# Two-layer graph network with residual layernorms: slot reuse rule for the streamed adjacency tiles

A Trainium2 kernel in raw Bass, reviewed for correctness before it was run.

## The reference

~~~python
import numpy as np
import jax
import jax.numpy as jnp
def _softmax(x, axis=-1):
    return jax.nn.softmax(x, axis=axis)
def _gelu(x):
    return jax.nn.gelu(x, approximate=True)
def _silu(x):
    return jax.nn.silu(x)
def _sigmoid(x):
    return jax.nn.sigmoid(x)
def _layernorm(x, axis=-1, eps=1e-05):
    m = jnp.mean(x, axis=axis, keepdims=True)
    v = jnp.var(x, axis=axis, keepdims=True)
    return (x - m) / jnp.sqrt(v + eps)
def _scatter_add(tgt, idx, src, axis=0):
    return tgt.at[idx].add(src)
def _segment_sum(src, seg, n):
    return jax.ops.segment_sum(src, seg, n)
kernel_name = 'mk_adj_resnorm_d2_adj_r2_c3e8ef'
def setup_inputs(seed: int=0):
    np.random.seed(seed)
    _w = jnp.asarray
    def _rec_inputs():
        import jax
        import jax.numpy as jnp
        _gk = jax.random.key(seed)
        x = -0.000929 + 1 * jax.random.normal(jax.random.fold_in(_gk, 1), (8192, 128), jnp.float32)
        _a = jax.random.bernoulli(jax.random.fold_in(_gk, 2), 0.000244141, (8192, 8192))
        _a = jnp.logical_or(_a, jnp.swapaxes(_a, -1, -2))
        _a = jnp.logical_or(_a, jnp.eye(8192, dtype=bool))
        _af = _a.astype(jnp.float32)
        _af = _af * jax.random.uniform(jax.random.fold_in(_gk, 3), (8192, 8192), jnp.float32, 0.05, 1)
        adj = _af
        return (x, adj)
    x, adj = _rec_inputs()
    def _L0_gnn_setup():
        import jax, jax.numpy as jnp
        import numpy as np
        OVERFLOW_MARGIN = 1e-08
        N, D, OUT = (4096, 128, 128)
        key = jax.random.key(seed)
        k1, k2, k3 = jax.random.split(key, 3)
        values = jax.random.normal(k1, (N, D), dtype=jnp.float32)
        adjacency = jax.random.uniform(k2, (N, N), dtype=jnp.float32)
        W = jax.random.normal(k3, (D, OUT), dtype=jnp.float32) * 0.05
        b = jnp.zeros((OUT,), dtype=jnp.float32)
        return {'values': values, 'adjacency': adjacency, 'W': W, 'b': b}
    _L0_gnn_all = _L0_gnn_setup()
    _L0_gnn_in = {k: v for k, v in _L0_gnn_all.items() if k in ('W', 'b')}
    del _L0_gnn_all
    def _L1_gnn_setup():
        import jax, jax.numpy as jnp
        import numpy as np
        N = 8192
        C = 128
        F = 128
        key = jax.random.key(seed)
        k1, k2, k3, k4 = jax.random.split(key, 4)
        X = jax.random.normal(k1, (N, C), dtype=jnp.float32)
        adj = jax.random.uniform(k2, (N, N), dtype=jnp.float32)
        W = jax.random.normal(k3, (C, F), dtype=jnp.float32) * 0.05
        b = jax.random.normal(k4, (F,), dtype=jnp.float32) * 0.05
        return {'X': X, 'adj': adj, 'W': W, 'b': b}
    _L1_gnn_all = _L1_gnn_setup()
    _L1_gnn_in = {k: v for k, v in _L1_gnn_all.items() if k in ('W', 'b')}
    del _L1_gnn_all
    return {'x': x, 'adj': adj, 'L0_gnn_W': _L0_gnn_in['W'], 'L0_gnn_b': _L0_gnn_in['b'], 'L1_gnn_W': _L1_gnn_in['W'], 'L1_gnn_b': _L1_gnn_in['b']}
def reference(x, adj, L0_gnn_W, L0_gnn_b, L1_gnn_W, L1_gnn_b):
    import jax
    import jax.numpy as jnp
    def _L0_gnn_ref(values, adjacency, W, b):
        import jax, jax.numpy as jnp
        import numpy as np
        OVERFLOW_MARGIN = 1e-08
        N, D, OUT = (4096, 128, 128)
        fc_sc = values @ W + b
        d = jnp.sum(adjacency, axis=1)
        d_inv_sqrt = 1.0 / (jnp.sqrt(d) + OVERFLOW_MARGIN)
        laplacian = adjacency * d_inv_sqrt[:, None] * d_inv_sqrt[None, :]
        return laplacian @ fc_sc
    def _L1_gnn_ref(X, adj, W, b):
        import jax, jax.numpy as jnp
        import numpy as np
        N = 8192
        C = 128
        F = 128
        adj_hat = adj + jnp.eye(adj.shape[0], dtype=adj.dtype)
        d_inv_sqrt = 1.0 / jnp.sqrt(jnp.sum(adj_hat, axis=1))
        adj_norm = adj_hat * d_inv_sqrt[:, None] * d_inv_sqrt[None, :]
        out = adj_norm @ (X @ W) + b
        return jax.nn.relu(out)
    x = _layernorm(x + _L0_gnn_ref(x, adj, L0_gnn_W, L0_gnn_b), axis=-1)
    x = _layernorm(x + _L1_gnn_ref(x, adj, L1_gnn_W, L1_gnn_b), axis=-1)
    return x
_drawn_inputs = setup_inputs
def setup_inputs(seed=0):
    import zlib
    import numpy as np
    out = dict(_drawn_inputs(seed))
    spreads = {'L0_gnn_b': (0.0, 0.1)}
    factors = {}
    for name, (base, spread) in spreads.items():
        noise = np.random.default_rng([zlib.crc32(name.encode()), seed]).standard_normal(out[name].shape)
        drawn = base * np.exp(spread * noise) if base else spread * noise
        out[name] = jnp.asarray(drawn.astype(out[name].dtype))
    for name, factor in factors.items():
        out[name] = (out[name] * factor).astype(out[name].dtype)
    return out
~~~

## The kernel before

This version deadlocked:

~~~text
DeadlockException: Deadlock detected!
simulate(): machine quiescent with 22 timeline(s) still parked — deadlock:
  core 0 I-1280: parked on SemWait { wait: SyncWait { sync_type: semaphore, id: 147, ant_name: Some("x1_ready"), wait_mode: sem_ge_imm, wait_value: Some(1), wait_reg: None }, receive_overhead_ns: 8 }
  core 0 I-1386: parked on DeviceAcquire { device: Engine { engine: PE, component: WAIT_STAGE }, role: OTHER, parts: DeviceParts { mask: 65535, mode: 0 } }
  core 0 I-1386: parked on SemWait { wait: SyncWait { sync_type: semaphore, id: 132, ant_name: Some("row_folded"), wait_mode: sem_ge_imm, wait_value: Some(1), wait_reg: None }, receive_overhead_ns: 29 }
  core 0 I-1387: parked on DeviceAcquire { device: Engine { engine: PE, component: WAIT_STAGE }, role: OTHER, parts: DeviceParts { mask: 65535, mode: 0 } }
  core 0 I-1388: parked on DeviceAcquire { device: Engine { engine: PE, component: WAIT_STAGE }, role: OTHER, parts: DeviceParts { mask: 65535, mode: 0 } }
  core 0 I-1389: parked on DeviceAcquire { device: Engine { engine: PE, component: WAIT_STAGE }, role: OTHER, parts: DeviceParts { mask: 65535, mode: 0 } }
  core 0 I-1391: parked on DeviceAcquire { device: Engine { engine: PE, component: WAIT_STAGE }, role: OTHER, parts: DeviceParts { mask: 65535, mode: 0 } }
  core 0 I-5052: parked on SemWait { wait: SyncWait { sync_type: semaphore, id: 136, ant_name: Some("deg_ready"), wait_mode: sem_ge_imm, wait_value: Some(1), wait_reg: None }, receive_overhead_ns: 8 }
[cut]
~~~

~~~python
from contextlib import ExitStack
import concourse.bass as bass
from concourse import mybir
P = 128
N = 8192
T = 512
Q = T // P
NB = N // T
TILE = Q * T
NEAR = 3
OWN_SLOTS = 10
LENT_SLOTS = 4
BANKS = 6
DEFER = 2
ALU = mybir.AluOpType
ACT = mybir.ActivationFunctionType
AX = mybir.AxisListType
F32 = mybir.dt.float32
def plan():
    loads = [(1, i, j) for i in range(NB) for j in range(NB)]
    loads += [(2, i, j) for i in reversed(range(NB - 1)) for j in reversed(range(i + 1, NB))]
    loads += [(3, i, j) for i in reversed(range(NB)) for j in reversed(range(i + 1))]
    number = {key: n for n, key in enumerate(loads)}
    steps = []
    def product(layer, sweep, i, j):
        steps.append(("product", layer, number[(sweep, i, j)], i, j))
    def scaled(i):
        for k in range(min(NEAR, i) + 1):
            product(0, 1, i - k, i)
    for i in range(NB):
        for j in range(i):
            if j == min(DEFER, i - 1):
                scaled(i - 1)
            product(0, 1, i, j)
        steps += [("features0", i), ("degree", i)]
    scaled(NB - 1)
    for sweep, i, j in loads[NB * NB:]:
        if sweep == 2 and j > i + NEAR:
            product(0, sweep, i, j)
        product(1, sweep, i, j)
    last0 = {}
    last1 = {}
    count = 0
    for s in steps:
        if s[0] == "product":
            (last0 if s[1] == 0 else last1)[s[3]] = count
            if s[1] == 1:
                last1.setdefault(("need", s[4]), count)
            count += 1
    before = {}
    turn0 = -1
    for i in reversed(range(NB)):
        need = last1[("need", i)]
        turn0 = min(max(last0[i] + 2, turn0 + 2), need)
        before.setdefault(turn0, []).append(("turn0", i))
        before.setdefault(min(turn0 + 2, need), []).append(("turn1", i))
        before.setdefault(min(turn0 + 3, need), []).append(("features1", i))
    for i in range(NB):
        before.setdefault(last1[i] + 2, []).append(("turn_out", i))
    out = []
    count = 0
    for s in steps:
        if s[0] == "product":
            out += before.pop(count, [])
            count += 1
        out.append(s)
    for at in sorted(before):
        out += before[at]
    return loads, out
def place(loads, steps):
    last_step = [-1] * len(loads)
    free_at = list(range(len(loads)))
    newest = 0
    unit = 0
    for s in steps:
        if s[0] == "product":
            newest = max(newest, s[2])
            free_at[s[2]] = newest
            last_step[s[2]] = unit
            unit += 1
    slots = OWN_SLOTS + LENT_SLOTS
    holds = [None] * slots
    slot_of, before = [], []
    for n, (sweep, _, _) in enumerate(loads):
        usable = range(slots if sweep == 1 else OWN_SLOTS)
        s = min(usable, key=lambda s: (-1 if holds[s] is None else free_at[holds[s]], s))
        assert holds[s] is None or free_at[holds[s]] < n
        slot_of.append(s)
        before.append(holds[s])
        holds[s] = n
    return slot_of, before, last_step
def groups(steps):
    first, last, kind_of = {}, {}, []
    unit = 0
    for s in steps:
        if s[0] == "product":
            _, layer, load, i, j = s
            g = (("early0" if j <= i + NEAR else "late0") if layer == 0 else ("right1" if j > i else "left1"), i)
            first.setdefault(g, unit)
            last[g] = unit
            kind_of.append(g)
            unit += 1
    bank, turn = {}, {}
    ends = [-1] * BANKS
    used = [0] * BANKS
    for g in sorted(first, key=lambda g: first[g]):
        b = min(range(BANKS), key=lambda b: ends[b])
        assert ends[b] < first[g]
        bank[g], turn[g] = b, used[b]
        ends[b] = last[g]
        used[b] += 1
    return kind_of, first, last, bank, turn
def gnn_kernel(
    nc: bass.Bass,
    x_rows: bass.AP,
    x_cols: bass.AP,
    adj_tiles: bass.AP,
    w0: bass.AP,
    b0: bass.AP,
    w1: bass.AP,
    b1: bass.AP,
    out: bass.AP,
    x1_rows: bass.AP,
):
    loads, steps = plan()
    slot_of, held_before, last_product = place(loads, steps)
    group_of, first, last, bank_of, bank_turn = groups(steps)
    SLOTS = OWN_SLOTS + LENT_SLOTS
    with ExitStack() as ctx:
        def sb(name, shape):
            return ctx.enter_context(nc.sbuf_tensor(name, shape, F32))
        def sem(name):
            return ctx.enter_context(nc.semaphore(name))
        sums_t = sb("sums_t", [P, NB, T])
        feat0 = sb("feat0", [P, NB * Q, P])
        feat1 = sb("feat1", [P, NB * Q, P])
        own = sb("own", [P, OWN_SLOTS, TILE])
        lent = feat1[:, :, :].rearrange("p (s a) f -> p s (a f)", s=LENT_SLOTS)
        scratch = sb("scratch", [P, 8 * T])
        run = scratch[:, 0:TILE]
        rowsum = scratch[:, 4 * T:5 * T]
        x_t = scratch[:, 5 * T:7 * T].rearrange("p (r n) -> p r n", r=2)
        biased = scratch[:, 7 * T:8 * T].rearrange("p (q f) -> p q f", q=Q)
        y_t = scratch[:, 0:2 * T].rearrange("p (r n) -> p r n", r=2)
        z = scratch[:, 2 * T:3 * T].rearrange("p (q f) -> p q f", q=Q)
        x1_back = scratch[:, 3 * T:5 * T].rearrange("p (r q f) -> p r q f", r=2, q=Q)
        o = scratch[:, 5 * T:7 * T].rearrange("p (r q f) -> p r q f", r=2, q=Q)
        x_in = sb("x_in", [P, 2, Q, P])
        h = sb("h", [P, Q, P])
        x1 = sb("x1", [P, Q, P])
        x1_t = sb("x1_t", [P, T])
        w0_sb = sb("w0_sb", [P, P])
        w1_sb = sb("w1_sb", [P, P])
        b0_sb = sb("b0_sb", [P, P])
        b1_sb = sb("b1_sb", [P, P])
        ident = sb("ident", [P, P])
        ones = sb("ones", [P, 1])
        scale = sb("scale", [P, NB, 2, Q])
        deg = sb("deg", [P, 2, Q])
        root = sb("root", [P, 2, Q])
        inv = sb("inv", [P, 2, Q])
        margin = sb("margin", [P, 2, Q])
        stats = sb("stats", [P, Q, 6])
        moments = sb("moments", [P, Q, 2])
        var = sb("var", [P, Q])
        sdev = sb("sdev", [P, Q])
        rstd = sb("rstd", [P, Q])
        def tile(n, q):
            s = slot_of[n]
            return (own[:, s, q * T:(q + 1) * T] if s < OWN_SLOTS
                    else lent[:, s - OWN_SLOTS, q * T:(q + 1) * T])
        def whole(n):
            s = slot_of[n]
            return own[:, s, :] if s < OWN_SLOTS else lent[:, s - OWN_SLOTS, :]
        acc = [ctx.enter_context(nc.psum_tensor(f"acc{b}", [P, T], F32)) for b in range(BANKS)]
        turned = ctx.enter_context(nc.psum_tensor("turned", [P, T], F32))
        mixed = ctx.enter_context(nc.psum_tensor("mixed", [P, T], F32))
        turned_q = turned[:, :].rearrange("p (q f) -> p q f", q=Q)
        mixed_q = mixed[:, :].rearrange("p (q f) -> p q f", q=Q)
        tile_landed = [sem(f"tile_landed{s}") for s in range(SLOTS)]
        bank_emptied = [sem(f"bank_emptied{b}") for b in range(BANKS)]
        const_landed = sem("const_landed")
        x_t_landed = [sem(f"x_t_landed{r}") for r in range(2)]
        x_landed = [sem(f"x_landed{r}") for r in range(2)]
        x1_back_landed = [sem(f"x1_back_landed{r}") for r in range(2)]
        zeroed = sem("zeroed")
        ident_ready = sem("ident_ready")
        consts_ready = sem("consts_ready")
        products_done = sem("products_done")
        tile_summed = sem("tile_summed")
        row_folded = sem("row_folded")
        mixed0_done = sem("mixed0_done")
        mixed0_used = sem("mixed0_used")
        degree_done = sem("degree_done")
        deg_ready = sem("deg_ready")
        root_ready = sem("root_ready")
        scale_ready = sem("scale_ready")
        feat0_ready = sem("feat0_ready")
        sums0_ready = sem("sums0_ready")
        late_sums0_ready = sem("late_sums0_ready")
        sums1_ready = sem("sums1_ready")
        turn0_done = sem("turn0_done")
        h_ready = sem("h_ready")
        var_ready = sem("var_ready")
        sdev_ready = sem("sdev_ready")
        x1_ready = sem("x1_ready")
        turn1_done = sem("turn1_done")
        x1_t_ready = sem("x1_t_ready")
        mixed1_done = sem("mixed1_done")
        feat1_ready = sem("feat1_ready")
        x1_stored = sem("x1_stored")
        y_t_ready = sem("y_t_ready")
        turn_out_done = sem("turn_out_done")
        z_ready = sem("z_ready")
        out_ready = sem("out_ready")
        out_stored = [sem(f"out_stored{r}") for r in range(2)]
        dve_step = sem("dve_step")
        def nth_up(i):
            return NB - 1 - i
        landings = []
        seen = [0] * SLOTS
        for n in range(len(loads)):
            seen[slot_of[n]] += 1
            landings.append(seen[slot_of[n]])
        norms = [(s[0], s[1]) for s in steps if s[0] in ("turn0", "turn_out")]
        norm_at = {key: n for n, key in enumerate(norms)}
        block = ctx.enter_context(nc.Block())
        @block.sync
        def _(sp):
            for dst, src in ((w0_sb[:, :], w0), (w1_sb[:, :], w1),
                             (b0_sb[:, :], b0.partition_broadcast(P)), (b1_sb[:, :], b1.partition_broadcast(P))):
                sp.dma_start(dst, src).then_inc(const_landed, 16)
            for n, (sweep, i, j) in enumerate(loads):
                if sweep == 1 and j == 0:
                    if i >= 2:
                        sp.wait_ge(mixed0_done, i - 1)
                    sp.dma_start(x_t[:, i % 2, :], x_cols[:, i * T:(i + 1) * T]).then_inc(x_t_landed[i % 2], 16)
                m = held_before[n]
                if m is not None:
                    if loads[m][0] == 1:
                        sp.wait_ge(tile_summed, m + 1)
                    if last_product[m] >= 0:
                        sp.wait_ge(products_done, last_product[m] + 1)
                sp.dma_start(whole(n), adj_tiles[i, j]).then_inc(tile_landed[slot_of[n]], 16)
        @block.gpsimd
        def _(pool):
            nc.gpsimd.memset(ident[:, :], 0.0).then_inc(zeroed, 1)
            pool.wait_ge(zeroed, 1)
            nc.gpsimd.affine_select(out=ident[:, :], in_=ident[:, :], compare_op=ALU.not_equal, fill=1.0,
                                    base=0, pattern=[[-1, P]], channel_multiplier=1).then_inc(ident_ready, 1)
            def load_x(i):
                r = nth_up(i) % 2
                pool.dma_start(x_in[:, r], x_rows[i]).then_inc(x_landed[r], 16)
            def load_x1(i):
                r = nth_up(i) % 2
                pool.dma_start(x1_back[:, r], x1_rows[i]).then_inc(x1_back_landed[r], 16)
            load_x(NB - 1)
            load_x(NB - 2)
            for i in reversed(range(NB)):
                pool.wait_ge(x1_ready, nth_up(i) + 1)
                pool.dma_start(x1_rows[i], x1[:, :, :]).then_inc(x1_stored, 16)
                if i >= 2:
                    load_x(i - 2)
            pool.wait_ge(x1_stored, 16 * NB)
            load_x1(NB - 1)
            load_x1(NB - 2)
            for i in reversed(range(NB)):
                r = nth_up(i) % 2
                pool.wait_ge(out_ready, nth_up(i) + 1)
                pool.dma_start(out[i], o[:, r]).then_inc(out_stored[r], 16)
                if i >= 2:
                    load_x1(i - 2)
            for r in range(2):
                pool.wait_ge(out_stored[r], 16 * (NB // 2))
        @block.tensor
        def _(pe):
            unit = 0
            for s in steps:
                kind, i = s[0], s[1]
                if kind == "product":
                    _, layer, n, i, j = s
                    g = group_of[unit]
                    if unit == first[g] and bank_turn[g] > 0:
                        pe.wait_ge(bank_emptied[bank_of[g]], bank_turn[g])
                    pe.wait_ge(tile_landed[slot_of[n]], 16 * landings[n])
                    if layer == 0:
                        pe.wait_ge(feat0_ready, j + 1)
                    else:
                        pe.wait_ge(feat1_ready, nth_up(j) + 1)
                    feat = feat0 if layer == 0 else feat1
                    for q in range(Q):
                        mm = nc.tensor.matmul(acc[bank_of[g]][:, :], feat[:, j * Q + q, :], tile(n, q),
                                              start=(unit == first[g] and q == 0),
                                              stop=(unit == last[g] and q == Q - 1))
                    mm.then_inc(products_done, 1)
                    unit += 1
                elif kind == "features0":
                    if i == 0:
                        pe.wait_ge(const_landed, 64)
                    else:
                        pe.wait_ge(mixed0_used, i)
                    pe.wait_ge(x_t_landed[i % 2], 16 * (i // 2 + 1))
                    for q in range(Q):
                        mm = nc.tensor.matmul(mixed_q[:, q, :], x_t[:, i % 2, q * P:(q + 1) * P], w0_sb[:, :],
                                              start=True, stop=True)
                    mm.then_inc(mixed0_done, 1)
                elif kind == "degree":
                    if i == 0:
                        pe.wait_ge(consts_ready, 1)
                    pe.wait_ge(row_folded, i + 1)
                    for q in range(Q):
                        mm = nc.tensor.matmul(turned[:, q:q + 1], rowsum[:, q * P:(q + 1) * P], ones[:, :],
                                              start=True, stop=True)
                    mm.then_inc(degree_done, 1)
                elif kind == "turn0":
                    if i == NB - 1:
                        pe.wait_ge(ident_ready, 1)
                        pe.wait_ge(deg_ready, NB)
                    else:
                        pe.wait_ge(h_ready, nth_up(i))
                    if i < NB - 1 - NEAR:
                        pe.wait_ge(late_sums0_ready, NB - 1 - NEAR - i)
                    else:
                        pe.wait_ge(sums0_ready, i + 1)
                    for q in range(Q):
                        mm = nc.tensor.transpose(turned_q[:, q, :], sums_t[:, i, q * P:(q + 1) * P], ident[:, :])
                    mm.then_inc(turn0_done, 1)
                elif kind == "turn1":
                    if i == NB - 1:
                        pe.wait_ge(mixed0_used, NB)
                    else:
                        pe.wait_ge(feat1_ready, nth_up(i))
                    pe.wait_ge(x1_ready, nth_up(i) + 1)
                    for q in range(Q):
                        mm = nc.tensor.transpose(mixed_q[:, q, :], x1[:, q, :], ident[:, :])
                    mm.then_inc(turn1_done, 1)
                elif kind == "features1":
                    pe.wait_ge(x1_t_ready, nth_up(i) + 1)
                    for q in range(Q):
                        mm = nc.tensor.matmul(mixed_q[:, q, :], x1_t[:, q * P:(q + 1) * P], w1_sb[:, :],
                                              start=True, stop=True)
                    mm.then_inc(mixed1_done, 1)
                elif kind == "turn_out":
                    if i == NB - 1:
                        pe.wait_ge(h_ready, NB)
                    else:
                        pe.wait_ge(z_ready, nth_up(i))
                    pe.wait_ge(y_t_ready, nth_up(i) + 1)
                    for q in range(Q):
                        mm = nc.tensor.transpose(turned_q[:, q, :], y_t[:, nth_up(i) % 2, q * P:(q + 1) * P],
                                                 ident[:, :])
                    mm.then_inc(turn_out_done, 1)
        @block.scalar
        def _(act):
            def root_of_variance(key):
                act.wait_ge(var_ready, norm_at[key] + 1)
                nc.scalar.activation(sdev[:, :], var[:, :], ACT.Sqrt).then_inc(sdev_ready, 1)
            unit = 0
            for s in steps:
                kind, i = s[0], s[1]
                if kind == "degree":
                    act.wait_ge(deg_ready, i + 1)
                    nc.scalar.activation(root[:, :, :], deg[:, :, :], ACT.Sqrt).then_inc(root_ready, 1)
                    act.wait_ge(scale_ready, i + 1)
                    act.wait_ge(mixed0_used, i + 1)
                    for q in range(Q):
                        ins = nc.scalar.activation(feat0[:, i * Q + q, :], biased[:, q, :], ACT.Copy,
                                                   scale=scale[:, i, 0, q:q + 1])
                    ins.then_inc(feat0_ready, 1)
                elif kind == "product":
                    g = group_of[unit]
                    if unit == last[g] and g[0] in ("early0", "right1"):
                        act.wait_ge(products_done, unit + 1)
                        nc.scalar.copy(sums_t[:, g[1], :], acc[bank_of[g]][:, :]).then_inc(bank_emptied[bank_of[g]], 1)
                        act.wait_ge(bank_emptied[bank_of[g]], bank_turn[g] + 1)
                        act.sem_inc(sums0_ready if g[0] == "early0" else sums1_ready, 1)
                    unit += 1
                elif kind == "turn0":
                    root_of_variance((kind, i))
                elif kind == "turn1":
                    act.wait_ge(turn1_done, nth_up(i) + 1)
                    nc.scalar.copy(x1_t[:, :], mixed[:, :]).then_inc(x1_t_ready, 1)
                elif kind == "features1":
                    act.wait_ge(mixed1_done, nth_up(i) + 1)
                    for q in range(Q):
                        ins = nc.scalar.activation(feat1[:, i * Q + q, :], mixed_q[:, q, :], ACT.Copy,
                                                   scale=scale[:, i, 1, q:q + 1])
                    ins.then_inc(feat1_ready, 1)
                elif kind == "turn_out":
                    root_of_variance((kind, i))
        @block.vector
        def _(dve):
            taken = [0]
            def then(ins):
                taken[0] += 1
                ins.then_inc(dve_step, 1)
                dve.wait_ge(dve_step, taken[0])
            nc.vector.memset(margin[:, 1, :], 0.0)
            nc.vector.memset(margin[:, 0, :], 1e-8)
            nc.vector.memset(ones[:, :], 1.0).then_inc(consts_ready, 1)
            dve.wait_ge(consts_ready, 1)
            def refine(dst, square, guess):
                then(nc.vector.tensor_scalar(guess, guess, 1e-30, None, ALU.max))
                then(nc.vector.reciprocal(dst, guess))
                then(nc.vector.tensor_tensor(dst, dst, square, ALU.mult))
                then(nc.vector.tensor_tensor(dst, dst, guess, ALU.add))
            def take_degree(i):
                dve.wait_ge(degree_done, i + 1)
                if i > 0:
                    dve.wait_ge(root_ready, i)
                nc.vector.tensor_copy(deg[:, 0, :], turned[:, 0:Q])
                nc.vector.tensor_scalar(deg[:, 1, :], turned[:, 0:Q], 1.0, None, ALU.add).then_inc(deg_ready, 1)
            def make_scale(i):
                dve.wait_ge(mixed0_done, i + 1)
                if i > 0:
                    dve.wait_ge(feat0_ready, i)
                for q in range(Q):
                    ins = nc.vector.tensor_tensor(biased[:, q, :], mixed_q[:, q, :], b0_sb[:, :], ALU.add)
                ins.then_inc(mixed0_used, 1)
                dve.wait_ge(root_ready, i + 1)
                refine(inv[:, :, :], deg[:, :, :], root[:, :, :])
                then(nc.vector.scalar_tensor_tensor(out=inv[:, :, :], in0=inv[:, :, :], scalar=0.5,
                                                    in1=margin[:, :, :], op0=ALU.mult, op1=ALU.add))
                nc.vector.reciprocal(scale[:, i, :, :], inv[:, :, :]).then_inc(scale_ready, 1)
            def normalise(key, dst, done):
                for q in range(Q):
                    ins = nc.vector.bn_stats(stats[:, q, :], h[:, q, :])
                then(ins)
                for q in range(Q):
                    ins = nc.vector.bn_aggr(moments[:, q, :], stats[:, q, :])
                then(ins)
                nc.vector.tensor_scalar(var[:, :], moments[:, :, 1], 1e-5, None, ALU.add).then_inc(var_ready, 1)
                dve.wait_ge(sdev_ready, norm_at[key] + 1)
                refine(rstd[:, :], var[:, :], sdev[:, :])
                then(nc.vector.tensor_scalar(rstd[:, :], rstd[:, :], 0.5, None, ALU.mult))
                then(nc.vector.reciprocal(rstd[:, :], rstd[:, :]))
                for q in range(Q):
                    ins = nc.vector.tensor_scalar(dst[:, q, :], h[:, q, :], moments[:, q, 0:1], rstd[:, q:q + 1],
                                                  ALU.subtract, ALU.mult)
                ins.then_inc(done, 1)
            for n in range(NB * NB):
                i, j = n // NB, n % NB
                dve.wait_ge(tile_landed[slot_of[n]], 16 * landings[n])
                if j == 0:
                    ins = nc.vector.tensor_copy(run, whole(n))
                else:
                    dve.wait_ge(tile_summed, n)
                    ins = nc.vector.tensor_tensor(run, run, whole(n), ALU.add)
                ins.then_inc(tile_summed, 1)
                if i > 0 and j == 0:
                    take_degree(i - 1)
                if i > 0 and j == 1:
                    make_scale(i - 1)
                if j == NB - 1:
                    dve.wait_ge(tile_summed, n + 1)
                    if i > 0:
                        dve.wait_ge(degree_done, i)
                    nc.vector.tensor_reduce(rowsum, run.rearrange("p (q n) -> p n q", q=Q), AX.X,
                                            ALU.add).then_inc(row_folded, 1)
            take_degree(NB - 1)
            make_scale(NB - 1)
            unit = 0
            for s in steps:
                kind, i = s[0], s[1]
                if kind == "product":
                    g = group_of[unit]
                    if unit == last[g] and g[0] == "late0":
                        dve.wait_ge(products_done, unit + 1)
                        dve.wait_ge(sums0_ready, g[1] + 1)
                        nc.vector.tensor_tensor(sums_t[:, g[1], :], sums_t[:, g[1], :], acc[bank_of[g]][:, :],
                                                ALU.add).then_inc(bank_emptied[bank_of[g]], 1)
                        dve.wait_ge(bank_emptied[bank_of[g]], bank_turn[g] + 1)
                        dve.sem_inc(late_sums0_ready, 1)
                    if unit == last[g] and g[0] == "left1":
                        r = nth_up(g[1]) % 2
                        dve.wait_ge(products_done, unit + 1)
                        if nth_up(g[1]) >= 2:
                            dve.wait_ge(turn_out_done, nth_up(g[1]) - 1)
                        if g[1] == NB - 1:
                            ins = nc.vector.tensor_copy(y_t[:, r, :], acc[bank_of[g]][:, :])
                        else:
                            dve.wait_ge(sums1_ready, nth_up(g[1]))
                            ins = nc.vector.tensor_tensor(y_t[:, r, :], acc[bank_of[g]][:, :], sums_t[:, g[1], :],
                                                          ALU.add)
                        ins.then_inc(bank_emptied[bank_of[g]], 1)
                        dve.wait_ge(bank_emptied[bank_of[g]], bank_turn[g] + 1)
                        dve.sem_inc(y_t_ready, 1)
                    unit += 1
                elif kind == "turn0":
                    dve.wait_ge(turn0_done, nth_up(i) + 1)
                    dve.wait_ge(x_landed[nth_up(i) % 2], 16 * (nth_up(i) // 2 + 1))
                    for q in range(Q):
                        ins = nc.vector.scalar_tensor_tensor(
                            out=h[:, q, :], in0=turned_q[:, q, :], scalar=scale[:, i, 0, q:q + 1],
                            in1=x_in[:, nth_up(i) % 2, q, :], op0=ALU.mult, op1=ALU.add)
                    ins.then_inc(h_ready, 1)
                    dve.wait_ge(h_ready, nth_up(i) + 1)
                    if i < NB - 1:
                        dve.wait_ge(turn1_done, nth_up(i))
                        dve.wait_ge(x1_stored, 16 * nth_up(i))
                    normalise((kind, i), x1, x1_ready)
                elif kind == "turn_out":
                    r = nth_up(i) % 2
                    dve.wait_ge(turn_out_done, nth_up(i) + 1)
                    dve.wait_ge(feat1_ready, nth_up(i) + 1)
                    nc.vector.tensor_tensor(z, turned_q[:, :, :], feat1[:, i * Q:(i + 1) * Q, :],
                                            ALU.add).then_inc(z_ready, 1)
                    dve.wait_ge(z_ready, nth_up(i) + 1)
                    for q in range(Q):
                        ins = nc.vector.scalar_tensor_tensor(
                            out=z[:, q, :], in0=z[:, q, :], scalar=scale[:, i, 1, q:q + 1],
                            in1=b1_sb[:, :], op0=ALU.mult, op1=ALU.add)
                    then(ins)
                    dve.wait_ge(x1_back_landed[r], 16 * (nth_up(i) // 2 + 1))
                    then(nc.vector.scalar_tensor_tensor(out=h[:, :, :], in0=z, scalar=0.0,
                                                        in1=x1_back[:, r], op0=ALU.max, op1=ALU.add))
                    if nth_up(i) >= 2:
                        dve.wait_ge(out_stored[r], 16 * (nth_up(i) // 2))
                    normalise((kind, i), o[:, r], out_ready)
def kernel(x, adj, L0_gnn_W, L0_gnn_b, L1_gnn_W, L1_gnn_b):
    import numpy as _np
    import concourse.bacc as _bacc
    from concourse.bass_utils import run_bass_kernel_spmd as _run
    arrays = {
        "x_rows": _np.ascontiguousarray(_np.asarray(x).reshape(NB, Q, P, P).transpose(0, 2, 1, 3)),
        "x_cols": _np.ascontiguousarray(_np.asarray(x).T),
        "adj_tiles": _np.ascontiguousarray(
            _np.asarray(adj).reshape(NB, T, NB, Q, P).transpose(0, 2, 4, 3, 1)).reshape(NB, NB, P, TILE),
        "w0": _np.ascontiguousarray(L0_gnn_W),
        "b0": _np.ascontiguousarray(L0_gnn_b),
        "w1": _np.ascontiguousarray(L1_gnn_W),
        "b1": _np.ascontiguousarray(L1_gnn_b),
    }
    nc = _bacc.Bacc("TRN2", target_bir_lowering=False, num_devices=1)
    args = [nc.dram_tensor(name, a.shape, F32, kind="ExternalInput").ap() for name, a in arrays.items()]
    args.append(nc.dram_tensor("out_rows", (NB, P, Q, P), F32, kind="ExternalOutput").ap())
    args.append(nc.dram_tensor("x1_rows", (NB, P, Q, P), F32, kind="Internal").ap())
    gnn_kernel(nc, *args)
    r = _run(nc, [arrays], core_ids=[0])
    got = r.results[0]["out_rows"]
    return _np.ascontiguousarray(got.transpose(0, 2, 1, 3)).reshape(N, P)
~~~

## The change

The kernel streams the 8192×8192 adjacency in 512×512 tiles through ten own slots, plus four borrowed from `feat1`. A static plan gives every load, matmul group and transpose its place, and hand-written semaphores tie the engines together. The change teaches `place` that a layer-0 product with feature block j cannot run until row j's scale exists. The vector engine makes that scale only after it has summed tile `NB * (j + 1) + 1`, so a tile held for such a product is not offered for reuse before that load.

~~~diff
--- before.py
+++ after.py
@@ -74,8 +74,10 @@
     unit = 0
     for s in steps:
         if s[0] == "product":
             newest = max(newest, s[2])
+            if s[1] == 0 and s[4] < NB - 1:
+                newest = max(newest, NB * (s[4] + 1) + 1)
             free_at[s[2]] = newest
             last_step[s[2]] = unit
             unit += 1
     slots = OWN_SLOTS + LENT_SLOTS
~~~

## The check

The check is the build for the chip, then a run in the instruction-level simulator with its race detector on. The run must end, and the outputs must be finite and agree with the reference within bounds. The ways it can end:

A. it passes
B. a data race: two accesses to the same memory (SBUF, PSUM or DRAM) that nothing orders, a PSUM bank conflict among them
C. a semaphore race: a wait that different increments can meet, or an increment or clear that is not ordered with a wait and can change what the wait sees
D. deadlock or hang: instructions wait on each other for ever, whether the build finds the cycle, the simulator stops, or the run times out
E. NaN or inf turns up in an output or on the way
F. wrong values: finite, but they differ from the reference by more than the check allows
G. a read of memory that was never written or still holds another tile's data, or an access out of bounds
H. the build refuses the kernel: no space, an operand or instruction that the hardware rules do not allow, or a check of the builder such as low-precision accumulation
I. the chip stops the program with an error

## The review, before the run

**The changed rule.** Before, product (0,0) got `free_at` 0, so load 14 took its slot and waited on a product that needs `feat0_ready` 1. That comes from `make_scale(0)`, which runs after tile 17. Now tile 0 gets 17 and tile (0,1) gets 33. Load 14 takes slot 4, whose tile 4 has no product and waits only on `tile_summed`. From row 3 on, `newest` already reaches 16(j+1)+1, so from there no `free_at` moves. For j = 15, product (15,15) is load 255, which is late enough.

**Slot count.** In sweep 1 the live tiles are those with 0 ≤ j−i ≤ 3. At the end of row i that is 4+3+2+1 = 10, and at the start of a row it is also 10. Fourteen slots suffice and the assert holds. At load 256 every `free_at` is at most 255. Later sweeps have the same lifetimes as before.

**Found safe in sweep 1.**
- `tile_landed`: one semaphore per slot; a refill waits for the sum and the last product.
- `x_t`: refilled after `mixed0_done` i−1.
- `rowsum`: rewritten after `degree_done`; `turned` is read before the next `row_folded`.
- `mixed`: PE waits `mixed0_used`; `biased` waits `feat0_ready`.
- `deg`/`root`: ordered through `root_ready` and `deg_ready`.
- Accumulators: at most five early rows are open on six banks, and each bank restarts after `bank_emptied`.
- `lent`/`feat1`: the first `features1` follows all sweep-1 products on PE.
- SBUF is about 206 KiB of 208. The earlier version built, and the change adds no memory.
- Arithmetic: one corrected square root, then the reciprocal; the degree layout matches the tile transpose.

**Least trusted place: `turn0` for row 15 at the end of sweep 1.** `scaled(15)` emits (15,15), (14,15), (13,15), (12,15). Sweep 1 has 120 + 58 = 178 products, so these are units 174 to 177. `last0[15]` is 174. The first layer-1 use of feature 15 is unit 178. `turn0 = min(max(last0[i] + 2, turn0 + 2), need)` therefore gives 176. PE order is: unit 174, unit 175, `turn0` 15, unit 176, unit 177.

For i = 15 PE executes `pe.wait_ge(sums0_ready, i + 1)`, which waits for 16. The scalar engine increments `sums0_ready` once per finished `early0` group, and there are exactly 16 groups.
- Rows 0 to 11 finish by `scaled(14)`: 12 increments.
- Row 15 finishes at unit 174 and row 14 at unit 175, giving 14.
- Row 13 finishes at unit 176 and row 12 at unit 177, both behind the wait in PE's own queue.

The semaphore can reach only 14, so PE never issues units 176 and 177. The count treats rows as finishing in ascending order, while the last four finish as 15, 14, 13, 12.

The scalar engine closes a second cycle. Its `turn0` step runs `root_of_variance`, which waits for `var_ready`, and this sits before its drains of units 176 and 177. `var_ready` needs the vector engine, which waits for `turn0_done`. Even a PE that ran ahead would not get the two missing increments.

The changed lines touch only slot choice. They move neither `turn0` nor its wait value. The earlier run stopped in row 0, so it never reached this point. No data or semaphore race was found on the path up to it.

Chances: A 2%, B 1%, C 1%, D 93%, E 0.5%, F 0.5%, G 0.5%, H 1%, I 0.5%.

Forecast: D

## The result

The version failed with a data race.

~~~text
RaceCondition: Single-core race (core 0)
WRITE(scratch) without proper synchronization with prior op READ(scratch) which is DVE instruction #20, but this WRITE is only synchronized with DVE instructions through #19.
Prior Instruction I-5533 : DVE TensorReduce wait:S[tile_summed]>=16 out=[dt.float32@scratch_set+2048:[[4096, 128], [1, 512]]] in=[dt.float32@scratch_set:[[4096, 128], [1, 512], [512, 4]]] op=AluOpType.add axis=AxisListType.X  update:S[row_folded]++1
Current Instruction I-5535 : DVE TensorCopy wait:S[tile_landed6]>=32 out=[dt.float32@scratch_set:[[4096, 128], [1, 2048]]] in=[dt.float32@own_set+12288:[[20480, 128], [1, 2048]]]  update:S[tile_summed]++1
~~~

## The repair

A later version passed the same check. Against the failing version:

~~~diff
--- before.py
+++ after.py
@@ -219,6 +219,7 @@
         dve_step = sem("dve_step")
         def nth_up(i):
             return NB - 1 - i
+        sums0_rows = [g[1] for g in sorted(last, key=lambda g: last[g]) if g[0] == "early0"]
         landings = []
         seen = [0] * SLOTS
         for n in range(len(loads)):
@@ -323,7 +324,7 @@
                     if i < NB - 1 - NEAR:
                         pe.wait_ge(late_sums0_ready, NB - 1 - NEAR - i)
                     else:
-                        pe.wait_ge(sums0_ready, i + 1)
+                        pe.wait_ge(sums0_ready, sums0_rows.index(i) + 1)
                     for q in range(Q):
                         mm = nc.tensor.transpose(turned_q[:, q, :], sums_t[:, i, q * P:(q + 1) * P], ident[:, :])
                     mm.then_inc(turn0_done, 1)
@@ -410,6 +411,7 @@
                 dve.wait_ge(degree_done, i + 1)
                 if i > 0:
                     dve.wait_ge(root_ready, i)
+                    dve.wait_ge(scale_ready, i)
                 nc.vector.tensor_copy(deg[:, 0, :], turned[:, 0:Q])
                 nc.vector.tensor_scalar(deg[:, 1, :], turned[:, 0:Q], 1.0, None, ALU.add).then_inc(deg_ready, 1)
             def make_scale(i):
@@ -424,6 +426,9 @@
                 then(nc.vector.scalar_tensor_tensor(out=inv[:, :, :], in0=inv[:, :, :], scalar=0.5,
                                                     in1=margin[:, :, :], op0=ALU.mult, op1=ALU.add))
                 nc.vector.reciprocal(scale[:, i, :, :], inv[:, :, :]).then_inc(scale_ready, 1)
+            def h_normalised(n):
+                kind, i = norms[n]
+                dve.wait_ge(x1_ready if kind == "turn0" else out_ready, nth_up(i) + 1)
             def normalise(key, dst, done):
                 for q in range(Q):
                     ins = nc.vector.bn_stats(stats[:, q, :], h[:, q, :])
@@ -444,6 +449,8 @@
                 i, j = n // NB, n % NB
                 dve.wait_ge(tile_landed[slot_of[n]], 16 * landings[n])
                 if j == 0:
+                    if i > 0:
+                        dve.wait_ge(row_folded, i)
                     ins = nc.vector.tensor_copy(run, whole(n))
                 else:
                     dve.wait_ge(tile_summed, n)
@@ -468,7 +475,7 @@
                     g = group_of[unit]
                     if unit == last[g] and g[0] == "late0":
                         dve.wait_ge(products_done, unit + 1)
-                        dve.wait_ge(sums0_ready, g[1] + 1)
+                        dve.wait_ge(sums0_ready, sums0_rows.index(g[1]) + 1)
                         nc.vector.tensor_tensor(sums_t[:, g[1], :], sums_t[:, g[1], :], acc[bank_of[g]][:, :],
                                                 ALU.add).then_inc(bank_emptied[bank_of[g]], 1)
                         dve.wait_ge(bank_emptied[bank_of[g]], bank_turn[g] + 1)
@@ -491,6 +498,8 @@
                 elif kind == "turn0":
                     dve.wait_ge(turn0_done, nth_up(i) + 1)
                     dve.wait_ge(x_landed[nth_up(i) % 2], 16 * (nth_up(i) // 2 + 1))
+                    if norm_at[(kind, i)] > 0:
+                        h_normalised(norm_at[(kind, i)] - 1)
                     for q in range(Q):
                         ins = nc.vector.scalar_tensor_tensor(
                             out=h[:, q, :], in0=turned_q[:, q, :], scalar=scale[:, i, 0, q:q + 1],
@@ -514,6 +523,7 @@
                             in1=b1_sb[:, :], op0=ALU.mult, op1=ALU.add)
                     then(ins)
                     dve.wait_ge(x1_back_landed[r], 16 * (nth_up(i) // 2 + 1))
+                    h_normalised(norm_at[(kind, i)] - 1)
                     then(nc.vector.scalar_tensor_tensor(out=h[:, :, :], in0=z, scalar=0.0,
                                                         in1=x1_back[:, r], op0=ALU.max, op1=ALU.add))
                     if nth_up(i) >= 2:
~~~

## Which parts matter

Each of these was run through the same check:

- the repair without its part at lines 471 to 471 (from `dve.wait_ge(sums0_ready, g[1] + 1)`) of the failing version: passed the check
- the repair without its part at lines 494 to 517 (from `for q in range(Q):`) of the failing version: passed the check
- only the part of the repair at lines 447 to 447 (from `ins = nc.vector.tensor_copy(run, whole(n))`) of the failing version: deadlocked ("DeadlockException: Deadlock detected! / simulate(): machine quiescent with 15 timeline(s) still parked — deadlock: /   core 0 I-1280: parked on SemWait { wait: SyncWait { sync_type: semaphore, id: 147, ant_name: Some("x1_ready"), wait_mode: sem_ge_imm, wait_value: Some(1), wait_reg: None }, receive_overhead_ns: 8 }")
- the repair without its part at lines 326 to 326 (from `pe.wait_ge(sums0_ready, i + 1)`) of the failing version: deadlocked ("DeadlockException: Deadlock detected! / simulate(): machine quiescent with 15 timeline(s) still parked — deadlock: /   core 0 I-1280: parked on SemWait { wait: SyncWait { sync_type: semaphore, id: 147, ant_name: Some("x1_ready"), wait_mode: sem_ge_imm, wait_value: Some(1), wait_reg: None }, receive_overhead_ns: 8 }")
- only the part of the repair at lines 222 to 222 (from `landings = []`) of the failing version: failed with a data race, as before
- only the part of the repair at lines 413 to 427 (from `nc.vector.tensor_copy(deg[:, 0, :], turned[:, 0:Q])`) of the failing version: failed with a data race, as before

## Why

**The fault.** `run` is `scratch[:, 0:TILE]`. The vector engine adds up one row of tiles there and folds it at the row's end:

`nc.vector.tensor_reduce(rowsum, run.rearrange("p (q n) -> p n q", q=Q), AX.X,` … `.then_inc(row_folded, 1)`

The next row opens with `ins = nc.vector.tensor_copy(run, whole(n))`. When `j == 0`, the only wait between the fold and that copy is on `tile_landed`. No wait orders the copy's write after the reduce's read.

**The message, counted out.**
- The vector stream starts with three memsets (#1 to #3). The copy of tile 0 is #4, and the adds of tiles 1 to 15 are #5 to #19. Row 0's reduce is #20, and it waits `tile_summed>=16`.
- That wait proves that #19 has ended. It says nothing of #20.
- By the new rule tile 0 stays until 17 and tile 1 until 33, so loads 14, 15 and 16 take slots 4, 5 and 6. Load 16 is the second landing in slot 6, hence `tile_landed6>=32` and `own_set+12288`, which is 6 × 2048 elements.
- I-5535 is therefore tile 16, the first tile of row 1. Its landing rests on a DMA that SP issued after `tile_summed` reached 7, the count for tile 6, so it carries no news of #20.

`take_degree(0)` waits for `degree_done`, which would imply that the fold had ended. It stands after the copy in program order.

**Why it appears now.** The version before had the same two lines. It stopped with PE waiting for `row_folded` at 1, so row 0's fold never took place. The changed lines let the stream reach tile 16; they do not create the race.

**What removes it.** `dve.wait_ge(row_folded, i)` before the copy, for `i > 0`, makes the copy wait for the reduce's own increment. This is a true ordering that also covers every later row. With that line alone the race report gave way to a deadlock.

**The second fault.** In PE's order `turn0` of row 15 stands before units 176 and 177. It waits for `sums0_ready` at 16. Rows 13 and 12 raise that semaphore only after units 176 and 177, so it stops at 14. `sums0_rows.index(i) + 1` asks for 13 instead, the place of row 15 in the real finishing order 0 to 11, 15, 14, 13, 12. The repair without this line deadlocked. The definition of `sums0_rows` is needed only as its table; alone it left the race as before.

**Parts unrelated to the result.**
- The change in the `late0` wait: the repair passed without it. Late groups exist only for rows 0 to 11, where the index equals the row, so the value is unchanged.
- The calls of `h_normalised`: the repair passed without them, and without them the helper has no caller.
- `dve.wait_ge(scale_ready, i)`: together with the helper it did not cure the race. By reading, it looks redundant: `refine` waits on `dve_step` after its read of `deg`, and `make_scale` waits `feat0_ready`, which the scalar engine raises only after `scale_ready`. The repair without this line was not run.

By reading, the smallest repair would be the `sums0_rows` table, the `turn0` wait and the `row_folded` wait together (not run as a set).

## On a chip

Harm on a chip from the race is not shown. The Trainium skill's page "VectorE: DVE Perf Modes" says that the drain between Vector instructions does not make a same-engine read-after-write safe and that an instruction that is not held starts earlier, but it measures no later write overtaking an earlier read, which is the case here. The vector queue is in order and the reduce is issued ahead of the copy, so a wrong sum looks unlikely, yet nothing shown guarantees it; the deadlock behind the race is a matter of semaphore counts in the code and would hang a chip too.

## The review in hindsight

The step that went wrong is "No data or semaphore race was found on the path up to it." The list of buffers found safe has "`rowsum`: rewritten after `degree_done`" but never lists `run`, the reduce's input. The review names no wait for this buffer, which in sweep 1 the vector engine alone touches.

The code itself does not trust engine order there. For `j > 0` it waits `dve.wait_ge(tile_summed, n)` between two instructions on that very buffer, and the helper `then` waits after each step. The branch for `j == 0` has no such wait, and the reduce's `row_folded` is awaited only by PE. Asking which wait covers the last reader of `run` at tile 16 would have found the gap.

The deadlock analysis was right as far as it went. With the race cured alone the kernel deadlocked, and so did the full repair without the `turn0` line. The review's account of units 174 to 177 and a count stuck at 14 fits both runs. It chose D because it found the second failure on the path and missed the first, which comes nearly a whole sweep earlier.

## What to carry to other kernels

When a change frees a kernel from a deadlock, review all the code behind the old stopping point as if it were new, because the run that deadlocked did not test it. For a buffer reused on one engine, find the wait that covers its last reader, above all at the first inner trip of each new outer trip, where the wait between inner trips may be skipped. Apart from the DMA's own data, a wait on a fresh DMA landing says nothing of another engine's work beyond what the waits of the DMA's issuer imply. Where a count stands for a set of finished rows, list the real finishing order before comparing it with an index.
